# A change to a kernel

A Trainium2 kernel in raw Bass. Each change is traced through the code before it is run; then its result is given, and at the end why.

## The inputs

From the reference program:

~~~python
kernel_name = 'mk_decoder_preln_d1_seqx_r8_2d640b'
~~~

The reference program's inputs, by name, type and shape:

~~~text
x: float32 [8, 128, 512]
ctx_4096: float32 [8, 128, 512]
L0_attn_w_q: float32 [512, 4096]
L0_attn_w_k: float32 [512, 1024]
L0_attn_w_v: float32 [512, 1024]
L0_attn_w_o: float32 [4096, 512]
L0_ffn_gate_qweight: int32 [64, 1376]
L0_ffn_gate_scales: float16 [4, 1376]
L0_ffn_gate_zeros: int32 [4, 172]
L0_ffn_up_qweight: int32 [64, 1376]
L0_ffn_up_scales: float16 [4, 1376]
L0_ffn_up_zeros: int32 [4, 172]
L0_ffn_down_qweight: int32 [172, 512]
L0_ffn_down_scales: float16 [11, 512]
L0_ffn_down_zeros: int32 [11, 64]
~~~

## The kernel

This version passes the check below. Parts that the changes do not touch are left out, as marked.

~~~python
from contextlib import ExitStack
import concourse.bass as bass
from concourse import mybir
ALU = mybir.AluOpType
ACT = mybir.ActivationFunctionType
AX_X = mybir.AxisListType.X
F32 = mybir.dt.float32
F32R = mybir.dt.float32r
F16 = mybir.dt.float16
I32 = mybir.dt.int32
P = 128
EPS = 1e-5
MASKED = -1e30
NIBBLES = 8
PRIME = 2
def decoder_kernel(nc, x, ctx_in, w_q, w_k, w_v, w_o,
                   gate_q, gate_s, gate_z, up_q, up_s, up_z, down_q, down_s, down_z, out):
    NB, S, H = x.shape
    T = NB * S
    HC = H // P
    NG = w_k.shape[1] // P
    HG = w_q.shape[1] // w_k.shape[1]
    HALF = 512
    NH = T // HALF
    BH = HALF // S
    INTER = gate_q.shape[1]
    NT = (INTER + P - 1) // P
    SCALE = float(P) ** -0.5
    assert S == P and H == HALF and NH == 2 and HG == 4 and NG % 2 == 0
    HBLK = ["k", "v"] + [f"q{j}" for j in range(HG)]
    BLOCKS = [(u, 1) for u in HBLK] + [(u, 0) for u in HBLK]
# ... lines 32 to 41 stand in the diff
    with ExitStack() as stack:
        def sem(name):
            return stack.enter_context(nc.semaphore(name))
        def allocator(scope):
            return lambda name, shape, dt=F32: scope.enter_context(nc.sbuf_tensor(name, shape, dt))
        sb = allocator(stack)
        xacc = sb("xacc", [P, NB, H])
        xn = sb("xn", [P, 2, H])
# ... lines 50 to 62 left out
        f_w = sb("f_w", [P, 2, HC, P])
# ... lines 64 to 68 left out
        rowinv = sb("rowinv", [P, 2, HG])
# ... lines 70 to 72 left out
        xinv = sb("xinv", [P, 2])
        part_i = sb("part_i", [P, 1], I32)
# ... lines 75 to 82 stand in the diff
            xt_lo = sb("xt_lo", [P, HC, T], F32R)
            wq_hi = sb("wq_hi", [P, HG, HC, P], F32R)
            wq_lo = sb("wq_lo", [P, HG, HC, P], F32R)
# ... lines 86 to 93 left out
            wo_hi = sb("wo_hi", [P, HG, H], F32R)
            wo_lo = sb("wo_lo", [P, HG, H], F32R)
            qt = sb("qt", [P, HG, T])
            kt = sb("kt", [P, T])
            vt = sb("vt", [P, HALF])
            v_hi = sb("v_hi", [P, NB, P], F32R)
            v_lo = sb("v_lo", [P, NB, P], F32R)
            probs = sb("probs", [P, 2, HG, P])
            pt_hi = sb("pt_hi", [P, HG, P], F32R)
# ... lines 103 to 125 stand in the diff
        consts_pool = sem("consts_pool")
        consts_dve = sem("consts_dve")
# ... lines 128 to 134 left out
        ln_lo = [sem(f"ln_lo{i}") for i in range(3)]
        w_hi = sem("w_hi")
        w_lo = sem("w_lo")
        proj_done = sem("proj_done")
        proj_out = sem("proj_out")
        vt_done = sem("vt_done")
        vt_hi = sem("vt_hi")
        vt_lo = sem("vt_lo")
# ... lines 143 to 152 left out
        pv_done = sem("pv_done")
        athi_ready = sem("athi_ready")
# ... lines 155 to 160 stand in the diff
        xs_exp = sem("xs_exp")
        xs_inv = sem("xs_inv")
# ... lines 163 to 168 left out
        fw_ready = sem("fw_ready")
        fhi_ready = sem("fhi_ready")
        flo_ready = sem("flo_ready")
        gu_done = sem("gu_done")
        sig_ready = sem("sig_ready")
        gs_ready = sem("gs_ready")
        int_ready = sem("int_ready")
# ... lines 176 to 182 left out
        CTX_BLOCKS = NG * NBLK
        LAST = NG - 1
        ATT = NG * NB
        TILES = NB
        def weight(unit, raw=False):
# ... lines 188 to 193 left out
        def width(n):
            return min(P, INTER - n * P)
        block = stack.enter_context(nc.Block())
        @block.sync
        def _(sp):
# ... lines 199 to 223 left out
            def load_down(c):
# ... lines 225 to 228 left out
                sp.dma_start(f_s[0:w, r, 0].rearrange("p a b -> p (a b)"),
                             down_s[c:c + 1, :].to_broadcast([w, H])).then_inc(ld_f[r], 16)
                sp.dma_start(f_z[0:w, r, 0].rearrange("p a b -> p (a b)"),
                             down_z[c:c + 1, :].to_broadcast([w, H // NIBBLES])).then_inc(ld_f[r], 16)
            for b in range(NB):
                sp.dma_start(xacc[:, b, :], x[b]).then_inc(ld_x[b], 16)
                if b == BH - 1:
                    load_w("k", 0)
                    load_w("v", 0)
                    load_w("q", 0)
# ... lines 239 to 244 stand in the diff
                    sp.wait_ge(w_lo, before + 1)
                    load_w("k", g + 1)
                    sp.wait_ge(w_lo, before + 2)
                    load_w("v", g + 1)
                    sp.wait_ge(w_lo, before + 2 + HG)
# ... lines 250 to 257 stand in the diff
                load_ffn(n)
            for c in range(NT):
                done = 2 * (NT - 1) if c == 0 else 2 * NT + c - 1
                sp.wait_ge(fm_ready, done)
                sp.wait_ge(fw_ready, done)
                load_down(c)
            for b in range(NB):
                sp.wait_ge(y_ready, b + 1)
                sp.dma_start(out[b], xacc[:, b, :]).then_inc(stored, 16)
            sp.wait_ge(stored, 16 * NB)
        @block.tensor
        def _(pe):
            for s in (score_done, pt_done, pv_done, o_done, gu_done):
                pe.sem_inc(s, PRIME)
            def passes(dst, a_hi, a_lo, b_hi, b_lo, start, stop):
                pe.matmul(dst, a_hi, b_hi, start=start, stop=False)
                pe.matmul(dst, a_hi, b_lo, start=False, stop=False)
                return pe.matmul(dst, a_lo, b_hi, start=False, stop=stop)
            def turn_tile(bank, src):
                for c in range(HC):
                    mm = pe.transpose(psum[:, bank, c * P:(c + 1) * P], src[:, c * P:(c + 1) * P], ident[:])
                return mm
            def project(unit, n, bank):
                hi, lo = weight(unit)
                cols = slice(n * HALF, (n + 1) * HALF)
                for c in range(HC):
                    mm = passes(psum[:, bank, :], hi[:, c, :], lo[:, c, :], xt_hi[:, c, cols],
                                xt_lo[:, c, cols], c == 0, c == HC - 1)
                mm.then_inc(proj_done, 1)
            def turn_v():
                for k in range(BH):
                    mm = pe.transpose(psum[:, BK_VT, k * P:(k + 1) * P], vt[:, k * P:(k + 1) * P], ident[:])
                mm.then_inc(vt_done, 1)
            pe.wait_ge(consts_pool, 4)
            for b in range(NB):
# ... lines 293 to 296 left out
                if b >= BH:
                    i = b - BH
                    pe.wait_ge(ln_lo[0], max(BH, b - 1))
                    pe.wait_ge(w_lo, i + 1)
                    if i >= 2:
                        pe.wait_ge(proj_out, i - 1)
                    project(HBLK[i], 0, BK_PROJ[i % 2])
            pe.wait_ge(ln_lo[0], NB)
            pe.wait_ge(proj_out, 2)
            turn_v()
            for i in range(NB - BH, FIRST_BLOCKS):
# ... lines 308 to 350 stand in the diff
                for t in range(SLOTS):
                    if t < NB:
                        pe.wait_ge(masked, step + t + PRIME)
                        pe.wait_ge(proj_out, blocks + (0 if t < BH else len(HBLK)))
                        for j in range(HG):
                            mm = pe.matmul(psum[:, BK_S, j * P:(j + 1) * P],
                                           qt[:, j, t * P:(t + 1) * P], kt[:, t * P:(t + 1) * P],
                                           start=True, stop=True)
                        mm.then_inc(score_done, 1)
                    if 1 <= t <= NB:
                        u = t - 1
                        pe.wait_ge(prob_ready, step + u + 1)
                        pe.wait_ge(ptlo_ready, step + u + PRIME)
                        for j in range(HG):
                            mm = pe.transpose(psum[:, BK_T, j * P:(j + 1) * P], probs[:, u % 2, j, :], ident[:])
                        mm.then_inc(pt_done, 1)
                    if t in TURN_V and (more or TURN_V[t] == 1):
                        n = TURN_V[t]
                        i = BLOCKS.index(("v", n))
# ... lines 370 to 375 stand in the diff
                            continue
                        k = HBLK.index(unit)
                        pe.wait_ge(w_lo, g * UNITS + (k + 1 if n == 1 else FIRST_UNITS + HG + k + 1))
# ... lines 379 to 385 stand in the diff
                        pe.wait_ge(vt_lo, g * NH + (1 if u < BH else 2))
                        pe.wait_ge(atlo_ready, step + u + PRIME)
                        passes(psum[:, BK_PV, :], v_hi[:, u, :], v_lo[:, u, :],
# ... lines 389 to 437 stand in the diff
                                f_lo[0:w, r, m].rearrange("p a b -> p (a b)"), c == 0, c == NT - 1)
                    if c == NT - 1:
                        mm.then_inc(down_done, 1)
                if c < NT - 1:
                    mm.then_inc(gu_done, 1)
        @block.scalar
        def _(act):
# ... lines 445 to 450 left out
            def project_out(unit, n, bank):
                cols = slice(n * HALF, (n + 1) * HALF)
# ... lines 453 to 460 left out
            def normalise(b, k, dst):
                act.wait_ge(rstd_ready[k], b + 1)
                if b >= 2:
                    act.wait_ge(ln_turned[k], b - 1)
                act.activation(dst[:, b % 2, :], xacc[:, b, :], ACT.Identity, bias=shift[:, b:b + 1],
                               scale=rstd[:, b:b + 1]).then_inc(ln_ready[k], 1)
            for i in range(NB + 1):
# ... lines 468 to 473 left out
                if i >= BH + 2:
                    j = i - BH - 2
                    act.wait_ge(proj_done, j + 1)
                    project_out(HBLK[j], 0, BK_PROJ[j % 2])
            for i in range(NB - BH - 1, FIRST_BLOCKS):
                if i == 3:
                    act.wait_ge(vt_done, 1)
# ... lines 481 to 495 stand in the diff
                    if b >= 2:
                        act.wait_ge(xc_done, b - 1)
                    act.activation(xprobs[:, b % 2, :], psum[:, BK_XS, 0:P], ACT.Exp,
                                   bias=xneg[:, b % 2:b % 2 + 1], scale=SCALE,
# ... lines 500 to 515 stand in the diff
                    if 1 <= t <= NB:
                        u = t - 1
                        act.wait_ge(pt_done, step + u + 1 + PRIME)
                        act.wait_ge(pv_done, step + u + PRIME)
                        act.copy(pt_hi[:], psum[:, BK_T, :].rearrange("p (a b) -> p a b", a=HG)
                                 ).then_inc(pthi_ready, 1)
                    if t < NB:
                        act.wait_ge(neg_ready, step + t + 1)
# ... lines 524 to 528 left out
                    if t in TURN_V and (more or TURN_V[t] == 1):
                        n = TURN_V[t]
# ... lines 531 to 536 stand in the diff
                            continue
                        act.wait_ge(proj_done, blocks + i + 1)
                        if unit == "v":
                            act.wait_ge(vt_done, g * NH + (2 - n))
                        else:
# ... lines 542 to 548 stand in the diff
                        act.wait_ge(o_done, step + u - 1 + PRIME)
# ... lines 550 to 556 stand in the diff
                                act.wait_ge(ld_w["o"], g * 16 + 16)
                                act.wait_ge(o_done, step + PRIME)
                            split_first(unit)
                        elif more:
                            act.wait_ge(ld_w[unit[0]], g * 16 + 32)
                            act.wait_ge(proj_done, blocks + BLOCKS.index((unit, 1)) + 1)
                            split_first(unit)
            with act.Fori(0, LAST) as g:
# ... lines 565 to 577 stand in the diff
                act.copy(f_hi[:, r, m, :, 0:w], f_w[:, m, :, 0:w]).then_inc(fhi_ready, 1)
            def tile_weights(n, r, w):
                for m in range(2):
                    weight_first(n * 2 + m, r, m, n * 2 + m - 3, w)
            def down_weights(c):
                w, r, m = width(c), (NT + c) % 2, (c // 2) % 2
                act.wait_ge(fw_ready, 2 * NT + c + 1)
                act.wait_ge(gu_done, (2 * (NT - 2 + c % 2) + m + 1 if c < 4 else 2 * NT + c - 3) + PRIME)
                act.copy(f_hi[0:w, r, m], f_w[0:w, c % 2]).then_inc(fhi_ready, 1)
            def inner(n, r, w):
                act.wait_ge(gu_done, n * 2 + 1 + PRIME)
                act.wait_ge(int_ready, n + PRIME)
                gate = psum[0:w, 4 * r:4 * r + 2, :].rearrange("p a b -> p (a b)")
                act.activation(f_sig[0:w, :], gate, ACT.Sigmoid).then_inc(sig_ready, 1)
            def inner_first(n, w):
# ... lines 593 to 601 stand in the diff
            for n in range(NT - 3, NT):
                inner(n, n % 2, width(n))
                if n + 1 < NT:
                    tile_weights(n + 1, (n + 1) % 2, width(n + 1))
# ... lines 606 to 616 left out
        def _(pool):
# ... lines 618 to 634 left out
            def inverse_deviation(b, k):
                v, r, n = vareps[:, b:b + 1], rstd[:, b:b + 1], newton[:, b:b + 1]
                pool.wait_ge(var_ready[k], b + 1)
                after(pool.tensor_scalar(v, meanvar[:, b, 1:2], EPS, 1.0, ALU.add, ALU.mult))
                after(pool.tensor_tensor(r, v, halfneg[:], ALU.pow))
                after(pool.tensor_tensor(n, r, r, ALU.mult))
                after(pool.tensor_tensor(n, n, v, ALU.mult))
                after(pool.tensor_scalar(n, n, -0.5, 1.5, ALU.mult, ALU.add))
                after(pool.tensor_tensor(r, r, n, ALU.mult))
                pool.tensor_scalar(shift[:, b:b + 1], meanvar[:, b, 0:1], r, -1.0, ALU.mult,
                                   ALU.mult).then_inc(rstd_ready[k], 1)
# ... lines 646 to 655 left out
            def group(g, more):
                step, n = g * NB, 0
                for t in range(SLOTS):
                    if t < NB:
                        pool.wait_ge(inv_ready, step + t + 1)
                        pool.tensor_tensor(probs[:, t % 2], probs[:, t % 2],
                                           rowinv[:, t % 2, :].unsqueeze(2).to_broadcast([P, HG, P]),
                                           ALU.mult).then_inc(prob_ready, 1)
                    for unit in SPLIT.get(t, ()):
# ... lines 665 to 682 stand in the diff
                                   ALU.mult).then_inc(fw_ready, 1)
            def second(unit, m, r, w):
                pool.wait_ge(fhi_ready, unit + 1)
                pool.tensor_tensor(f_lo[:, r, m, :, 0:w], f_w[:, m, :, 0:w],
                                   f_hi[:, r, m, :, 0:w].bitcast(F32), ALU.subtract).then_inc(flo_ready, 1)
            with pool.Fori(0, LAST) as g:
                group(g, True)
# ... lines 690 to 699 stand in the diff
                    scaled(n * 2 + m, m, r, w)
                for m in range(2):
                    second(n * 2 + m, m, r, w)
            def down_weights(c):
                w, r, unit, m = width(c), (NT + c) % 2, 2 * NT + c, c % 2
                pool.wait_ge(fm_ready, unit + 1)
                pool.wait_ge(flo_ready, unit - 1)
                pool.tensor_tensor(f_w[0:w, m], f_m[0:w, m], f_s[0:w, r, 0], ALU.mult).then_inc(fw_ready, 1)
                pool.wait_ge(fhi_ready, unit + 1)
                k = (c // 2) % 2
                pool.tensor_tensor(f_lo[0:w, r, k], f_w[0:w, m], f_hi[0:w, r, k].bitcast(F32),
                                   ALU.subtract).then_inc(flo_ready, 1)
            def inner_second(n, w):
                pool.wait_ge(inthi_ready, n + 1)
                at = bass.ds(n, 1)
# ... lines 715 to 723 stand in the diff
                if n + 1 < NT:
                    tile_weights(n + 1, (n + 1) % 2, width(n + 1))
                else:
                    down_weights(0)
                inner_second(n, width(n))
# ... lines 729 to 731 left out
        def _(dve):
# ... lines 733 to 739 left out
            def count(b, k):
                after(dve.bn_stats(stats[:, b, :], xacc[:, b, :]))
                dve.bn_aggr(meanvar[:, b, :], stats[:, b, :]).then_inc(var_ready[k], 1)
            def tile_second(b, k, hi, lo, bank):
                dve.wait_ge(ln_hi[k], b + 1)
                cols = slice(b * P, (b + 1) * P)
                dve.tensor_tensor(lo[:, :, cols], psum[:, bank, :].rearrange("p (c t) -> p c t", c=HC),
                                  hi[:, :, cols].bitcast(F32), ALU.subtract).then_inc(ln_lo[k], 1)
# ... lines 748 to 756 left out
            def v_second(n):
                dve.tensor_tensor(v_lo[:, n * BH:(n + 1) * BH, :],
                                  psum[:, BK_VT, :].rearrange("p (a b) -> p a b", a=BH),
                                  v_hi[:, n * BH:(n + 1) * BH, :].bitcast(F32),
                                  ALU.subtract).then_inc(vt_lo, 1)
            dve.wait_ge(vt_hi, 1)
            v_second(0)
            def cross_max(t):
                b = t - AT_SIM
                if 0 <= b < NB:
                    r = slice(b % 2, b % 2 + 1)
                    dve.wait_ge(xs_done, b + 1)
# ... lines 769 to 777 stand in the diff
                    r = slice(b % 2, b % 2 + 1)
                    dve.wait_ge(xs_exp, b + 1)
                    dve.reciprocal(xinv[:, r], xsum[:, r]).then_inc(xs_inv, 1)
# ... lines 781 to 788 stand in the diff
                                      ALU.add).then_inc(x_added, 1)
                    dve.wait_ge(x_added, b + 1)
# ... lines 791 to 797 stand in the diff
                        dve.wait_ge(pt_done, step + t - 1 + PRIME)
                        dve.tensor_tensor(probs[:, r], psum[:, BK_S, :].rearrange("p (a b) -> p a b", a=HG),
                                          causal[:].unsqueeze(1).to_broadcast([P, HG, P]),
                                          ALU.add).then_inc(masked, 1)
                        dve.wait_ge(masked, step + t + 1 + PRIME)
                        dve.tensor_reduce(rowmax[:, r, :], probs[:, r], AX_X, ALU.max).then_inc(maxed, 1)
                        dve.wait_ge(maxed, step + t + 1)
                        dve.tensor_scalar(negmax[:, r, :], rowmax[:, r, :], -SCALE, None,
                                          ALU.mult).then_inc(neg_ready, 1)
                    if 1 <= t <= NB:
                        u = t - 1
                        dve.wait_ge(pthi_ready, step + u + 1)
                        dve.tensor_tensor(pt_lo[:], psum[:, BK_T, :].rearrange("p (a b) -> p a b", a=HG),
# ... lines 811 to 826 stand in the diff
                    if 1 <= t <= NB:
                        u = t - 1
                        dve.wait_ge(athi_ready, step + u + 1)
# ... lines 830 to 841 stand in the diff
            def unpack(m, r, w, loads, unit, group_step, free, down=False):
                dve.wait_ge(ld_f[r], loads)
                if down:
                    q, z = f_q[0:w, r, 0], f_z[0:w, r, 0].rearrange("p a b -> p (a b)")
                    zn, dst = f_zn[0:w].rearrange("p a b -> p (a b)"), f_m[0:w, m]
                    zb = z.unsqueeze(2).to_broadcast([w, H // NIBBLES, NIBBLES])
                    zo = zn.rearrange("p (a b) -> p a b", b=NIBBLES)
                    sh = z_shift[0:w].unsqueeze(1).to_broadcast([w, H // NIBBLES, NIBBLES])
                    zn = f_zn[0:w]
                    rows = w
                else:
                    zw = w // NIBBLES
                    q, z = f_q[:, r, m, :, 0:w], f_z[:, r, m, :, 0:zw]
                    zn, dst = f_zn[:, :, 0:w], f_m[:, m, :, 0:w]
                    zb = z.unsqueeze(3).to_broadcast([P, HC, zw, NIBBLES])
                    zo = zn.rearrange("p c (a b) -> p c a b", b=NIBBLES)
                    sh = z_shift[:].unsqueeze(1).unsqueeze(1).to_broadcast([P, HC, zw, NIBBLES])
                    rows = P
                if free:
                    dve.wait_ge(fm_ready, unit)
                dve.tensor_scalar(q, q, q_shift[0:rows, 0:1], 15, ALU.logical_shift_right,
                                  ALU.bitwise_and).then_inc(fq_step, 1)
                dve.tensor_tensor(zo, zb, sh, ALU.logical_shift_right).then_inc(fq_step, 1)
                dve.wait_ge(fq_step, group_step + 2)
                dve.tensor_scalar(zn, zn, 15, None, ALU.bitwise_and).then_inc(fq_step, 1)
                dve.wait_ge(fq_step, group_step + 3)
                if not isinstance(unit, int) or unit >= 2:
                    dve.wait_ge(fw_ready, unit - 1)
                dve.scalar_tensor_tensor(dst, q, -1.0, zn, ALU.add, ALU.subtract).then_inc(fm_ready, 1)
# ... lines 871 to 882 stand in the diff
            def down_weights(c):
                r = (NT + c) % 2
                tiles = (NT + 1 - r) // 2
                loads = tiles * TILE_LOADS + (c // 2 + 1) * DOWN_LOADS
                unpack(c % 2, r, width(c), loads, 2 * NT + c, 6 * NT + 3 * c, True, down=True)
            def inner(n, r, w):
                gate = psum[0:w, 4 * r:4 * r + 2, :].rearrange("p a b -> p (a b)")
                up = psum[0:w, 4 * r + 2:4 * r + 4, :].rearrange("p a b -> p (a b)")
                dve.wait_ge(sig_ready, n + 1)
                dve.tensor_tensor(f_sig[0:w, :], gate, f_sig[0:w, :], ALU.mult).then_inc(gs_ready, 1)
                dve.wait_ge(gs_ready, n + 1)
# ... lines 894 to 903 stand in the diff
                    tile_weights(n + 2, n % 2, width(n + 2), (n + 2) // 2)
                else:
                    down_weights(n + 2 - NT)
                inner(n, n % 2, width(n))
            for c in range(2, NT):
# ... lines 909 to 931 left out
~~~

## The check

Each version is built for the chip and then run in the instruction-level simulator with its race detector on. The run must end, and the outputs must be finite and agree with the reference within bounds. A version can fail by a data race, a semaphore race, a deadlock, NaN or inf, wrong values, a read of memory that it has not written, or a refusal by the build. The simulator fills memory that was never written with NaN and refuses most reads of bytes that still belong to an earlier tile.

## Change 1, to the kernel above

~~~diff
--- before.py
+++ after.py
@@ -32,10 +32,15 @@
     NBLK = len(BLOCKS)
     FILL = {0: [0, 1], 1: [2, 3], 2: [4], 3: [5], 4: [6], 5: [7], 6: [8], 7: [9], 8: [10], 9: [11]}
     TURN_V = {1: 1, 6: 0}
-    CTX_FILL = {4: [0, 1, 2, 3], 5: [4, 5, 6, 7]}
+    CTX_FILL = {t: (2 * (t - 2), 2 * (t - 2) + 1) for t in range(2, 2 + NB // 2)}
     SLOTS = NB + 2
-    AT_NORM2, AT_SIM, AT_CONTEXT, AT_NORM3, AT_SECOND3 = 4, 5, 6, 7, 8
-    ALL_SLOTS = NB + AT_SECOND3
+    AT_NORM2, AT_SIM, AT_NORM3 = 3, 4, 6
+    ALL_SLOTS = NB + AT_NORM3
+    EARLY = 4
+    EARLY_TILES = 2
+    EARLY_UNPACK = {1: 0, 2: 1, 3: 2, 4: 3}
+    EARLY_SCALE = {2: 0, 3: 1, 5: 2, 6: 3}
+    EARLY_SECOND = {4: 0, 5: 1, 6: 2, 7: 3}
     SPLIT = {0: ["o0", "o1"], 1: ["o2", "o3"], 2: ["k"], 3: ["v"], 4: ["q0"], 5: ["q1"], 6: ["q2"], 7: ["q3"]}
     FIRST_UNITS = len(HBLK)
     UNITS = len(HBLK) + HG
@@ -75,8 +80,11 @@
         q_shift = sb("q_shift", [P, 1], I32)
         z_shift = sb("z_shift", [P, NIBBLES], I32)
         psum = stack.enter_context(nc.psum_tensor("psum", [P, 8, HALF], F32))
-        BK_S, BK_T, BK_PV, BK_O, BK_VT, BK_PROJ = 0, 1, 2, 3, 4, (5, 6)
-        BK_XT, BK_XS, BK_XC, BK_FT = BK_VT, 7, 5, 6
+        BK_S, BK_T, BK_PV, BK_O, BK_VT, BK_PROJ = 0, 2, 4, 6, 1, (3, 5)
+        BK_XT, BK_XS, BK_XC, BK_FT = BK_VT, 7, 3, 5
+        CTX_BANK = [BK_XS] * 4 + [BK_FT] * 4
+        def gate_up_bank(r, m, h):
+            return 4 * r + 2 * m + h
         with ExitStack() as scope:
             sb = allocator(scope)
             xt_hi = sb("xt_hi", [P, HC, T], F32R)
@@ -103,23 +111,24 @@
             pt_lo = sb("pt_lo", [P, HG, P], F32R)
             at_hi = sb("at_hi", [P, 2, HG, P], F32R)
             at_lo = sb("at_lo", [P, 2, HG, P], F32R)
+            cx = sb("cx", [P, NB, H])
         with ExitStack() as scope:
             sb = allocator(scope)
-            cx = sb("cx", [P, NB, H])
-            cxt = sb("cxt", [P, HC, T])
-            query_t = sb("query_t", [P, 2, HC, P])
-            xprobs = sb("xprobs", [P, 2, P])
-        with ExitStack() as scope:
-            sb = allocator(scope)
-            int_hi = sb("int_hi", [P, NT, T], F32R)
             ft_hi = sb("ft_hi", [P, HC, T], F32R)
             ft_lo = sb("ft_lo", [P, HC, T], F32R)
-            int_lo = sb("int_lo", [P, NT, T], F32R)
             f_hi = sb("f_hi", [P, 2, 2, HC, P], F32R)
             f_lo = sb("f_lo", [P, 2, 2, HC, P], F32R)
+            with ExitStack() as cross_scope:
+                sb = allocator(cross_scope)
+                cxt = sb("cxt", [P, HC, T])
+                query_t = sb("query_t", [P, 2, HC, P])
+                xprobs = sb("xprobs", [P, 2, P])
+            sb = allocator(scope)
             f_sig = sb("f_sig", [P, T])
             f_int = sb("f_int", [P, T])
             y16 = sb("y16", [P, 2, H], F16)
+            int_hi = sb("int_hi", [P, NT, T], F32R)
+            int_lo = sb("int_lo", [P, NT, T], F32R)
         ld_x = [sem(f"ld_x{b}") for b in range(NB)]
         ld_w = {k: sem(f"ld_w{k}") for k in "qkvo"}
         ld_cx = sem("ld_cx")
@@ -155,6 +164,8 @@
         atlo_ready = sem("atlo_ready")
         o_done = sem("o_done")
         o_added = sem("o_added")
+        cx_turned = sem("cx_turned")
+        cx_out = sem("cx_out")
         xs_done = sem("xs_done")
         xs_max = sem("xs_max")
         xs_neg = sem("xs_neg")
@@ -239,6 +250,7 @@
             load_w("o", 0)
             load_ffn(0)
             load_ffn(1)
+            sp.dma_start(cx[:], ctx_in.rearrange("b c s -> c b s")).then_inc(ld_cx, 16)
             for g in range(NG):
                 before = g * UNITS + (0 if g == 0 else HG)
                 if g + 1 < NG:
@@ -250,8 +262,6 @@
                     load_w("q", g + 1)
                     sp.wait_ge(w_lo, g * UNITS + FIRST_UNITS + HG)
                     load_w("o", g + 1)
-            sp.wait_ge(proj_done, CTX_BLOCKS)
-            sp.dma_start(cx[:], ctx_in.rearrange("b c s -> c b s")).then_inc(ld_cx, 16)
             for n in range(2, NT):
                 sp.wait_ge(fm_ready, 2 * (n - 1))
                 sp.wait_ge(fw_ready, 2 * (n - 1))
@@ -308,43 +318,63 @@
                 pe.wait_ge(w_lo, i + 1)
                 pe.wait_ge(proj_out, i - 1)
                 project(HBLK[i], 0, BK_PROJ[i % 2])
-            def cross_first(t):
-                for b in CTX_FILL.get(t, ()):
+            def out_heads(g, u):
+                step = g * NB
+                pe.wait_ge(atlo_ready, step + u + 1 + PRIME)
+                pe.wait_ge(w_lo, g * UNITS + FIRST_UNITS + HG)
+                pe.wait_ge(o_added, step + u + PRIME)
+                for j in range(HG):
+                    mm = passes(psum[:, BK_O, :], at_hi[:, u % 2, j, :], at_lo[:, u % 2, j, :],
+                                wo_hi[:, j, :], wo_lo[:, j, :], j == 0, j == HG - 1)
+                mm.then_inc(o_done, 1)
+            def turn_context(t, k):
+                if t in CTX_FILL:
+                    b = CTX_FILL[t][k]
                     if b == 0:
                         pe.wait_ge(ld_cx, 16)
-                    pe.wait_ge(proj_out, CTX_BLOCKS + b - 1)
-                    turn_tile(BK_PROJ[b % 2], cx[:, b, :]).then_inc(proj_done, 1)
+                    elif CTX_BANK[b] == CTX_BANK[b - 1]:
+                        pe.wait_ge(cx_out, b)
+                    else:
+                        pe.wait_ge(proj_out, CTX_BLOCKS)
+                    turn_tile(CTX_BANK[b], cx[:, b, :]).then_inc(cx_turned, 1)
+            def cross_scores(t):
                 b = t - AT_SIM
                 if 0 <= b < NB:
                     pe.wait_ge(ln_hi[1], b + 1)
-                    pe.wait_ge(proj_out, CTX_BLOCKS + b + 1)
+                    pe.wait_ge(cx_out, max(b + 1, CTX_BANK.index(BK_FT)))
                     if b >= 1:
                         pe.wait_ge(xs_exp, b)
                     for c in range(HC):
                         mm = pe.matmul(psum[:, BK_XS, 0:P], query_t[:, b % 2, c, :],
                                        cxt[:, c, b * P:(b + 1) * P], start=(c == 0), stop=(c == HC - 1))
                     mm.then_inc(xs_done, 1)
+            def turn_queries(t):
                 b = t - AT_NORM2
                 if 0 <= b < NB:
                     pe.wait_ge(ln_ready[1], b + 1)
                     if b >= 1:
                         pe.wait_ge(ln_hi[1], b)
+                    else:
+                        pe.wait_ge(vt_lo, NG * NH)
                     turn_tile(BK_XT, xn[:, b % 2, :]).then_inc(ln_turned[1], 1)
-            def cross_second(t):
-                b = t - AT_CONTEXT
+            def cross_output(t):
+                b = t - AT_SIM
                 if 0 <= b < NB:
                     pe.wait_ge(xs_prob, b + 1)
                     if b == 0:
-                        pe.wait_ge(proj_out, CTX_BLOCKS + NB)
+                        pe.wait_ge(proj_out, CTX_BLOCKS)
                     else:
                         pe.wait_ge(x_added, b)
                     pe.matmul(psum[:, BK_XC, :], xprobs[:, b % 2, :], cx[:, b, :],
                               start=True, stop=True).then_inc(xc_done, 1)
+            def turn_third(t):
                 b = t - AT_NORM3
                 if 0 <= b < NB:
                     pe.wait_ge(ln_ready[2], b + 1)
                     if b >= 1:
                         pe.wait_ge(ln_lo[2], b)
+                    else:
+                        pe.wait_ge(cx_out, NB)
                     turn_tile(BK_FT, xm[:, b % 2, :]).then_inc(ln_turned[2], 1)
             def group(g, more):
                 step, blocks = g * NB, g * NBLK + FIRST_BLOCKS
@@ -370,6 +400,8 @@
                         pe.wait_ge(proj_out, blocks + i + 1)
                         pe.wait_ge(vt_lo, g * NH + (2 - n))
                         turn_v()
+                    if not more:
+                        turn_context(t, 0)
                     for i in FILL[t]:
                         unit, n = BLOCKS[i]
                         if n == 0 and not more:
@@ -379,7 +411,10 @@
                         pe.wait_ge(proj_out, blocks + i - 1)
                         project(unit, n, BK_PROJ[i % 2])
                     if not more:
-                        cross_first(t)
+                        cross_scores(t)
+                        if t >= EARLY:
+                            out_heads(g, t - 2)
+                        turn_queries(t)
                     if 1 <= t <= NB:
                         u = t - 1
                         pe.wait_ge(ptlo_ready, step + u + 1 + PRIME)
@@ -389,49 +424,59 @@
                                pt_hi[:].rearrange("p a b -> p (a b)"), pt_lo[:].rearrange("p a b -> p (a b)"),
                                True, True).then_inc(pv_done, 1)
                     if not more:
-                        cross_second(t)
-                    if t >= 2:
-                        u = t - 2
-                        pe.wait_ge(atlo_ready, step + u + 1 + PRIME)
-                        pe.wait_ge(w_lo, g * UNITS + FIRST_UNITS + HG)
-                        pe.wait_ge(o_added, step + u + PRIME)
-                        for j in range(HG):
-                            mm = passes(psum[:, BK_O, :], at_hi[:, u % 2, j, :], at_lo[:, u % 2, j, :],
-                                        wo_hi[:, j, :], wo_lo[:, j, :], j == 0, j == HG - 1)
-                        mm.then_inc(o_done, 1)
+                        turn_context(t, 1)
+                        cross_output(t)
+                        turn_third(t)
+                    if t >= 2 and (more or t < EARLY):
+                        out_heads(g, t - 2)
             with pe.Fori(0, LAST) as g:
                 group(g, True)
             group(LAST, False)
+            def gate_up(n, r, w, m, h):
+                pe.wait_ge(flo_ready, n * 2 + m + 1)
+                for c in range(HC):
+                    cols = slice(h * HALF, (h + 1) * HALF)
+                    mm = passes(psum[0:w, gate_up_bank(r, m, h), :], f_hi[:, r, m, c, 0:w],
+                                f_lo[:, r, m, c, 0:w], ft_hi[:, c, cols], ft_lo[:, c, cols],
+                                c == 0, c == HC - 1)
+                if h == NH - 1:
+                    mm.then_inc(gu_done, 1)
+            def inner_tile(n, r, w):
+                pe.wait_ge(int_ready, n + PRIME - 1)
+                for m in range(2):
+                    for h in range(NH):
+                        gate_up(n, r, w, m, h)
             for t in range(SLOTS, ALL_SLOTS):
-                cross_first(t)
-                cross_second(t)
+                cross_scores(t)
+                turn_queries(t)
+                k = t - SLOTS
+                if k == 0:
+                    pe.wait_ge(ln_lo[2], BH)
+                    pe.wait_ge(o_added, ATT + PRIME)
+                if k < EARLY_TILES * 2:
+                    gate_up(k // 2, k // 2, P, k % 2, 0)
+                cross_output(t)
+                turn_third(t)
             pe.wait_ge(ln_lo[2], NB)
-            def gate_up(n, r, w):
+            for n in range(EARLY_TILES):
                 for m in range(2):
-                    pe.wait_ge(flo_ready, n * 2 + m + 1)
-                    if m == 0:
-                        pe.wait_ge(int_ready, n + PRIME - 1)
-                    for h in range(NH):
-                        for c in range(HC):
-                            cols = slice(h * HALF, (h + 1) * HALF)
-                            mm = passes(psum[0:w, 4 * r + 2 * m + h, :], f_hi[:, r, m, c, 0:w],
-                                        f_lo[:, r, m, c, 0:w], ft_hi[:, c, cols], ft_lo[:, c, cols],
-                                        c == 0, c == HC - 1)
-                    mm.then_inc(gu_done, 1)
-            with pe.Fori(0, (NT - 3) // 2) as pair:
+                    gate_up(n, n, P, m, 1)
+            with pe.Fori(0, (NT - 3 - EARLY_TILES) // 2) as pair:
                 for r in range(2):
-                    gate_up(pair * 2 + r, r, P)
+                    inner_tile(pair * 2 + EARLY_TILES + r, r, P)
             for n in range(NT - 3, NT):
-                gate_up(n, n % 2, width(n))
+                inner_tile(n, n % 2, width(n))
+            last_r = (NT - 1) % 2
+            free_last = [gate_up_bank(last_r, m, h) for h in range(NH) for m in range(2)]
+            free_first = [b for b in range(NB) if b not in free_last]
             for c in range(NT):
                 w, r, m = width(c), (NT + c) % 2, (c // 2) % 2
                 pe.wait_ge(flo_ready, 2 * NT + c + 1)
                 pe.wait_ge(intlo_ready, c + 1 + PRIME)
-                for k in range(NB):
-                    b = (k + BH) % NB if c == 0 else k
-                    if c == 0 and k == 0:
+                for b in free_first + free_last if c == 0 else range(NB):
+                    if c == 0 and b == free_first[0]:
                         pe.wait_ge(int_ready, NT - 1 + PRIME)
-                    if c == 0 and b == 0:
+                    if c == 0 and b == free_last[0]:
                         pe.wait_ge(int_ready, NT + PRIME)
                     mm = passes(psum[:, b, :], int_hi[0:w, c, b * P:(b + 1) * P], int_lo[0:w, c, b * P:(b + 1) * P],
                                 f_hi[0:w, r, m].rearrange("p a b -> p (a b)"),
@@ -481,15 +526,13 @@
                     v_first(0)
                 act.wait_ge(proj_done, i + 1)
                 project_out(HBLK[i], 0, BK_PROJ[i % 2])
-            def cross_first(t):
-                b = t - AT_NORM2
-                if 0 <= b < NB:
-                    normalise(b, 1, xn)
-                for b in CTX_FILL.get(t, ()):
-                    act.wait_ge(proj_done, CTX_BLOCKS + b + 1)
+            def context_first(t, k):
+                if t in CTX_FILL:
+                    b = CTX_FILL[t][k]
+                    act.wait_ge(cx_turned, b + 1)
                     act.copy(cxt[:, :, b * P:(b + 1) * P],
-                             psum[:, BK_PROJ[b % 2], :].rearrange("p (c t) -> p c t", c=HC)
-                             ).then_inc(proj_out, 1)
+                             psum[:, CTX_BANK[b], :].rearrange("p (c t) -> p c t", c=HC)).then_inc(cx_out, 1)
+            def cross_exp(t):
                 b = t - AT_SIM
                 if 0 <= b < NB:
                     act.wait_ge(xs_neg, b + 1)
@@ -500,16 +543,24 @@
                                    accum_out=xsum[:, b % 2:b % 2 + 1]).then_inc(xs_exp, 1)
                 b = t - AT_NORM2
                 if 0 <= b < NB:
+                    normalise(b, 1, xn)
+            def queries_out(t):
+                b = t - AT_NORM2
+                if 0 <= b < NB:
                     act.wait_ge(ln_turned[1], b + 1)
                     if b >= 2:
                         act.wait_ge(xs_done, b - 1)
                     act.copy(query_t[:, b % 2], psum[:, BK_XT, :].rearrange("p (c t) -> p c t", c=HC)
                              ).then_inc(ln_hi[1], 1)
-            def cross_second(t):
+            def third(t):
                 b = t - AT_NORM3
                 if 0 <= b < NB:
                     normalise(b, 2, xm)
                     tile_first(b, 2, ft_hi, BK_FT)
+            def early_first(unit):
+                act.wait_ge(fw_ready, unit + 1)
+                act.wait_ge(proj_done, CTX_BLOCKS)
+                act.copy(f_hi[:, unit // 2, unit % 2], f_w[:, unit % 2]).then_inc(fhi_ready, 1)
             def group(g, more):
                 step, blocks = g * NB, g * NBLK + FIRST_BLOCKS
                 for t in range(SLOTS):
@@ -531,6 +582,8 @@
                         act.wait_ge(vt_done, g * NH + (3 - n))
                         act.wait_ge(pv_done, step + (0 if n == 1 else BH) + PRIME)
                         v_first(n)
+                    if not more:
+                        context_first(t, 0)
                     for i in FILL[t]:
                         unit, n = BLOCKS[i]
                         if n == 0 and not more:
@@ -542,7 +595,8 @@
                             act.wait_ge(score_done, step + (0 if n == 1 else BH) + PRIME)
                         project_out(unit, n, BK_PROJ[i % 2])
                     if not more:
-                        cross_first(t)
+                        cross_exp(t)
+                        queries_out(t)
                     if 1 <= t <= NB:
                         u = t - 1
                         act.wait_ge(pv_done, step + u + 1 + PRIME)
@@ -550,7 +604,10 @@
                         act.copy(at_hi[:, u % 2], psum[:, BK_PV, :].rearrange("p (a b) -> p a b", a=HG)
                                  ).then_inc(athi_ready, 1)
                     if not more:
-                        cross_second(t)
+                        context_first(t, 1)
+                        third(t)
+                        if t in EARLY_SECOND:
+                            early_first(EARLY_SECOND[t])
                     for unit in SPLIT.get(t, ()):
                         if unit[0] == "o":
                             if unit == "o0":
@@ -565,13 +622,9 @@
                 group(g, True)
             group(LAST, False)
             for t in range(SLOTS, ALL_SLOTS):
-                cross_first(t)
-                cross_second(t)
-                if t == SLOTS:
-                    act.wait_ge(o_done, ATT + PRIME)
-                    for m in range(2):
-                        act.wait_ge(fw_ready, m + 1)
-                        act.copy(f_hi[:, 0, m], f_w[:, m]).then_inc(fhi_ready, 1)
+                cross_exp(t)
+                queries_out(t)
+                third(t)
             def weight_first(unit, r, m, before, w):
                 act.wait_ge(fw_ready, unit + 1)
                 act.wait_ge(gu_done, before + PRIME)
@@ -593,9 +646,14 @@
                 act.wait_ge(int_ready, n + 1 + PRIME)
                 act.copy(int_hi[0:w, bass.ds(n, 1), :].rearrange("p a b -> p (a b)"),
                          f_int[0:w, :]).then_inc(inthi_ready, 1)
-            with act.Fori(0, (NT - 3) // 2) as pair:
+            inner(0, 0, P)
+            tile_weights(2, 0, P)
+            inner_first(0, P)
+            inner(1, 1, P)
+            inner_first(1, P)
+            with act.Fori(0, (NT - 3 - EARLY_TILES) // 2) as pair:
                 for r in range(2):
-                    n = pair * 2 + r
+                    n = pair * 2 + EARLY_TILES + r
                     inner(n, r, P)
                     tile_weights(n + 1, 1 - r, P)
                     inner_first(n, P)
@@ -665,18 +723,23 @@
                         if unit[0] == "o" or more:
                             n += 1
                             split_second(unit, g * UNITS + FIRST_UNITS + n)
-                    if not more and t == 3:
-                        scaled(0, 0, 0, P)
-                        scaled(1, 1, 0, P)
                     if not more:
                         cross(t)
+                        if t in EARLY_SECOND:
+                            unit = EARLY_SECOND[t]
+                            second(unit, unit % 2, unit // 2, P)
+                        if t in EARLY_SCALE:
+                            unit = EARLY_SCALE[t]
+                            if unit >= 2:
+                                pool.wait_ge(flo_ready, unit - 1)
+                            scaled(unit, unit % 2, unit // 2, P)
             def cross(t):
+                b = t - AT_NORM3 + 1
+                if 0 <= b < NB:
+                    inverse_deviation(b, 2)
                 b = t - AT_NORM2 + 1
                 if 0 <= b < NB:
                     inverse_deviation(b, 1)
-                b = t - AT_CONTEXT
-                if 0 <= b < NB:
-                    inverse_deviation(b, 2)
             def scaled(unit, m, r, w):
                 pool.wait_ge(fm_ready, unit + 1)
                 pool.tensor_tensor(f_w[:, m, :, 0:w], f_m[:, m, :, 0:w], f_s[:, r, m, :, 0:w],
@@ -690,10 +753,6 @@
             group(LAST, False)
             for t in range(SLOTS, ALL_SLOTS):
                 cross(t)
-                if t == SLOTS:
-                    pool.wait_ge(o_done, ATT + PRIME)
-                    second(0, 0, 0, P)
-                    second(1, 1, 0, P)
             def tile_weights(n, r, w):
                 for m in range(2):
                     pool.wait_ge(flo_ready, n * 2 + m - 1)
@@ -715,9 +774,12 @@
                 pool.tensor_tensor(int_lo[0:w, at, :].rearrange("p a b -> p (a b)"), f_int[0:w, :],
                                    int_hi[0:w, at, :].rearrange("p a b -> p (a b)").bitcast(F32),
                                    ALU.subtract).then_inc(intlo_ready, 1)
-            with pool.Fori(0, (NT - 3) // 2) as pair:
+            tile_weights(2, 0, P)
+            inner_second(0, P)
+            inner_second(1, P)
+            with pool.Fori(0, (NT - 3 - EARLY_TILES) // 2) as pair:
                 for r in range(2):
-                    n = pair * 2 + r
+                    n = pair * 2 + EARLY_TILES + r
                     tile_weights(n + 1, 1 - r, P)
                     inner_second(n, P)
             for n in range(NT - 3, NT):
@@ -769,9 +831,6 @@
                     dve.tensor_reduce(xmax[:, r], psum[:, BK_XS, 0:P], AX_X, ALU.max).then_inc(xs_max, 1)
                     dve.wait_ge(xs_max, b + 1)
                     dve.tensor_scalar(xneg[:, r], xmax[:, r], -SCALE, None, ALU.mult).then_inc(xs_neg, 1)
-                b = t - AT_SECOND3
-                if 0 <= b < NB:
-                    tile_second(b, 2, ft_hi, ft_lo, BK_FT)
             def cross_inverse(t):
                 b = t - AT_SIM
                 if 0 <= b < NB:
@@ -781,8 +840,20 @@
                     dve.wait_ge(xs_inv, b + 1)
                     dve.tensor_scalar(xprobs[:, b % 2, :], xprobs[:, b % 2, :], xinv[:, r], None,
                                       ALU.mult).then_inc(xs_prob, 1)
+            def third_second(t):
+                b = t - AT_NORM3
+                if 0 <= b < NB:
+                    tile_second(b, 2, ft_hi, ft_lo, BK_FT)
+            def add_heads(g, u):
+                dve.wait_ge(o_done, g * NB + u + 1 + PRIME)
+                dve.tensor_tensor(xacc[:, u, :], psum[:, BK_O, :], xacc[:, u, :],
+                                  ALU.add).then_inc(o_added, 1)
+            def add_and_count(g, u):
+                add_heads(g, u)
+                dve.wait_ge(o_added, g * NB + u + 1 + PRIME)
+                count(u, 1)
             def cross_last(t):
-                b = t - AT_CONTEXT
+                b = t - AT_NORM3 + 1
                 if 0 <= b < NB:
                     dve.wait_ge(xc_done, b + 1)
                     dve.tensor_tensor(xacc[:, b, :], psum[:, BK_XC, :], xacc[:, b, :],
@@ -791,7 +862,7 @@
                     count(b, 2)
             def group(g, more):
                 step = g * NB
-                for t in range(SLOTS + 1):
+                for t in range(SLOTS + 1 if more else SLOTS):
                     if t < NB:
                         r = t % 2
                         dve.wait_ge(score_done, step + t + 1 + PRIME)
@@ -811,16 +882,20 @@
                                           pt_hi[:].bitcast(F32), ALU.subtract).then_inc(ptlo_ready, 1)
                     if not more:
                         cross_max(t)
-                    if t >= 3:
-                        u = t - 3
-                        dve.wait_ge(o_done, step + u + 1 + PRIME)
-                        dve.tensor_tensor(xacc[:, u, :], psum[:, BK_O, :], xacc[:, u, :],
-                                          ALU.add).then_inc(o_added, 1)
+                    if t >= 3 and (more or t < EARLY):
+                        add_heads(g, t - 3)
                     if t < NB:
                         dve.wait_ge(exp_done, step + t + 1)
                         dve.reciprocal(rowinv[:, t % 2, :], rowsum[:, t % 2, :]).then_inc(inv_ready, 1)
                     if not more:
                         cross_inverse(t)
+                        if t > AT_SIM:
+                            cross_last(t)
+                        if t == EARLY - 1:
+                            dve.wait_ge(o_added, step + t - 2 + PRIME)
+                            count(t - 3, 1)
+                        if t >= EARLY:
+                            add_and_count(g, t - 2)
                     if t in TURN_V and (more or TURN_V[t] == 1):
                         dve.wait_ge(vt_hi, g * NH + (3 - TURN_V[t]))
                         v_second(TURN_V[t])
@@ -830,12 +905,12 @@
                         dve.tensor_tensor(at_lo[:, u % 2], psum[:, BK_PV, :].rearrange("p (a b) -> p a b", a=HG),
                                           at_hi[:, u % 2].bitcast(F32), ALU.subtract).then_inc(atlo_ready, 1)
                     if not more:
-                        if t >= 3:
-                            dve.wait_ge(o_added, step + t - 2 + PRIME)
-                            count(t - 3, 1)
-                        cross_last(t)
-                        if t in (1, 2):
-                            unpack(t - 1, 0, P, TILE_LOADS, t - 1, 3 * (t - 1), t > 1)
+                        if t == EARLY - 1:
+                            add_and_count(g, t - 2)
+                        third_second(t)
+                        if t in EARLY_UNPACK:
+                            unit = EARLY_UNPACK[t]
+                            unpack(unit % 2, unit // 2, P, TILE_LOADS, unit, 3 * unit, unit > 0)
             dve.wait_ge(consts_dve, 1)
             TILE_LOADS = 16 * 2 * (HC + 2)
             DOWN_LOADS = 16 * 3
@@ -871,12 +946,15 @@
             with dve.Fori(0, LAST) as g:
                 group(g, True)
             group(LAST, False)
-            for t in range(SLOTS + 1, ALL_SLOTS + 1):
+            for t in range(SLOTS, ALL_SLOTS):
                 cross_max(t)
                 cross_inverse(t)
                 cross_last(t)
-            for m in range(2):
-                unpack(m, 1, P, TILE_LOADS, 2 + m, 6 + 3 * m, True)
+                third_second(t)
+                k = t - SLOTS
+                if k < 4:
+                    unpack(k % 2, k // 2, P, 2 * TILE_LOADS, 4 + k, 3 * (4 + k), True)
+            assert ALL_SLOTS - SLOTS == 4
             def tile_weights(n, r, w, uses):
                 for m in range(2):
                     unpack(m, r, w, uses * TILE_LOADS + TILE_LOADS, n * 2 + m, n * 6 + 3 * m, True)
@@ -894,10 +972,12 @@
                 dve.wait_ge(gu_done, n * 2 + 2 + PRIME)
                 dve.wait_ge(intlo_ready, n + PRIME)
                 dve.tensor_tensor(f_int[0:w, :], up, f_sig[0:w, :], ALU.mult).then_inc(int_ready, 1)
-            with dve.Fori(0, (NT - 3) // 2) as pair:
+            for n in range(EARLY_TILES):
+                inner(n, n, P)
+            with dve.Fori(0, (NT - 3 - EARLY_TILES) // 2) as pair:
                 for r in range(2):
-                    n = pair * 2 + r
-                    tile_weights(n + 2, r, P, pair + 1)
+                    n = pair * 2 + EARLY_TILES + r
+                    tile_weights(n + 2, r, P, pair + 2)
                     inner(n, r, P)
             for n in range(NT - 3, NT):
                 if n + 2 < NT:
~~~

### Trace

1. The diff, in order.
- Constants: context turns move to slots 2 to 5, AT_NORM2/SIM/NORM3 become 3/4/6, and the EARLY tables are new.
- PSUM: S0 T2 PV4 O6 VT/XT1 PROJ(3,5) XC3 FT5 XS7, with CTX_BANK 7 then 5.
- SBUF: `cx` joins the attention scope. ft, f_hi and f_lo come first in the later scope. cxt, query_t and xprobs are nested and reused by f_sig and later buffers.
- Semaphores: cx_turned and cx_out.
- SP: cx is loaded early.
- PE: out_heads, the cross pieces, early half-tiles and a new down bank order.
- ACT, Pool, DVE: matching moves, tiles 0 and 1 prepared inside the last group, and loops that start at tile 2.

2. Overlay in KiB from the scope base: xt_hi 0-16, xt_lo 16-32, wq_hi 32-40, wq_lo 40-48. The lines after them are left out; wo_hi, wo_lo, qt and the rest follow. Later scope: ft_hi 0-16, ft_lo 16-32, f_hi 32-40, f_lo 40-48, cxt 48-64, query_t 64-68, xprobs 68-69. `early_first` writes f_hi over wq_hi after `act.wait_ge(proj_done, CTX_BLOCKS)`. The count is 6 first blocks, 12 per looped group and 6 in the last, which is 12·NG, so every projection is complete. Pool's f_lo follows fhi_ready. ft_hi starts at slot 6, past slot 3 where block 5 is projected.

3. Does cxt, written at slot 2, hit a live weight while q2 and q3 are still to project (FILL[2]=[4], FILL[3]=[5])? Those read 0-48 only. The k and v projections (blocks 0 and 1) precede the turn on PE, and the Trainium skill (TensorE) says matmuls complete in program order; cx_turned carries that to ACT. What sits at 48-69 is in left-out lines. Eight lines fit k/v hi and lo (8 KiB) plus raw q, k, v, o (20 KiB), which puts wo_hi at 76. Raw o could matter only if it lay below 64, and no printed line shows that. xprobs comes after PE's `w_lo` wait in out_heads(0).

4. Space. The first scope grows by 16 KiB. Its former partner already held int_hi, int_lo, ft and f, so the maximum grows by less if NT is large. The base sizes are partly left out, so no total can be formed.

5. Context turns. b=0 waits ld_cx. b=1..3 wait cx_out≥b on bank 7. b=4 waits `proj_out, CTX_BLOCKS` before bank 5, whose last user is block 5. Each cx_out wait names a copy that ACT issues one position earlier: context_first(t,0) comes before FILL and context_first(t,1) after at_hi, with PE in matching order. Scores b=0 wait cx_out≥max(1,4), so bank 7 is drained; b=4 waits 5. turn_third b=0 waits cx_out 8 before using bank 5. cross_output b=0 waits proj_out for bank 3. XT takes bank 1 after vt_lo≥NG·2: one initial increment, two per looped group and one last give exactly 2·NG.

6. Is there a cycle around slot 3? Pool in slot 2 waits for var_ready[1]≥1, which comes from DVE slot 3, `count(t - 3, 1)`. DVE needs o_done for tile 0 (PE, end of slot 2), score 3 and the exp of tile 3. PE's transposes of tile 2 need prob_ready 3, which Pool sent before blocking. Count(0) runs, Pool sends rstd, ACT normalises, and PE turns queries 0. PE then reaches out_heads(1), and DVE's at_lo(2) comes before add_and_count(1). Pool scales unit 0, and DVE's unit 2 unpack at slot 3 waits fw_ready≥1. No cycle there.

7. Middle slots 4 and 5. PE: scores(0) need ln_hi 1 and cx_out 4, both from ACT slot 3. out_heads(2) needs atlo for tile 2 (DVE slot 3) and o_added for tile 1. DVE slot 4: max waits xs_done; inverse waits xs_exp, which ACT issues before queries_out; then add_and_count(2). Slot 5: cross_last(0) needs xc_done 1 from PE slot 4; Pool's inverse_deviation(0,2) follows it, as DVE does cross_last before add_and_count(3). Pool's order in `cross` (2 first, then 1) matches. A third-norm start at slot 6 uses rstd_ready[2] from slot 5.

8. Early FFN units. f_w[0] is rewritten by unit 2 at slot 5 after flo_ready≥1 (second(0), slot 4), and f_w[1] by unit 3 at slot 6 after flo_ready≥2. Units 2 and 3 use r=1 with one TILE_LOADS. ACT's early_first(3) at slot 7 needs fw_ready 4 from Pool slot 6. SP's reload of r=0 waits fm and fw ≥2, and of r=1 ≥4.

9. Does the tail unpack deadlock? DVE unit 6 (t=12) waits fw_ready≥5, while Pool scales unit 4 only after its tail loop. Pool's last blocking entry is b=7, k=2 at t=12, fed by DVE cross_last(7), which precedes unpack(6). Then tile_weights(2) scales 4 and 5 before either `second`; that meets units 6 and 7 (≥6). Units 4 and 5 need 3 and 4, already present. The load count 2·TILE_LOADS is each r's second tile.

10. Early half-tiles at t=10..13 use banks 4r+2m = 0, 2, 4, 6: S, T, PV, O. PE waits `o_added, ATT + PRIME`; o_done for tile 7 came after atlo 8, so all DVE and ACT readers of 0, 2 and 4 are done, and the add itself drained 6. Columns 0-511 need ln_lo[2]≥4, sent by DVE at t=9. Banks 1, 3, 5 and 7 wait for ln_lo[2]≥8, which lies behind every x_added and exp. gu_done rises only at h=1, so its readers see both halves.

11. Steady loop. PE tile 2 waits int_ready≥3, one real increment past PRIME, so banks 0-3 are read. ACT weight_first(4) waits gu_done 1+PRIME, tile 0 gate. DVE inner(1) waits intlo for tile 0, reached through ACT inner_first(0) and Pool inner_second(0). Loop tile n=2 unpacks tile 4 with loads (0+2+1)·TILE_LOADS, its third use of r=0. The loop covers n=2..NT-4 for odd NT, as the old one needed. f_sig over cxt starts after gu_done, hence after the last scores.

12. Down projection: NT odd gives last_r 0, free_last [0,2,1,3] and free_first 4..7. The first wait, NT-1, frees banks 4-7 and the second, NT, frees 0-3. All eight are covered, each accumulated with its own start.

13. No printed line yields a fault. The riskiest new access is cxt and xprobs over the weight region during the last group, closed for k and v by PE order plus cx_turned, with left-out allocation lines as residual risk, and SBUF space next. The forecast is a pass.

Verdict before the run: it passes the check (chance of passing: 80 in 100).

### Result

The version passed the check.

## Why change 1 passed

A near version deadlocked:

~~~text
DeadlockException: Deadlock detected!
simulate(): machine quiescent with 49 timeline(s) still parked — deadlock:
  core 0 I-1254: parked on SemWait { wait: SyncWait { sync_type: semaphore, id: 156, ant_name: Some("o_added"), wait_mode: sem_ge_imm, wait_value: Some(60), wait_reg: None }, receive_overhead_ns: 29 }
  core 0 I-147: parked on SemWait { wait: SyncWait { sync_type: semaphore, id: 171, ant_name: Some("fw_ready"), wait_mode: sem_ge_imm, wait_value: Some(2), wait_reg: None }, receive_overhead_ns: 0 }
[cut]
~~~

From that version to this one (the hunks that bear on the fault; 3 others are left out):

~~~diff
--- before.py
+++ after.py
@@ -849,4 +849,8 @@
                 dve.tensor_tensor(xacc[:, u, :], psum[:, BK_O, :], xacc[:, u, :],
                                   ALU.add).then_inc(o_added, 1)
+            def add_and_count(g, u):
+                add_heads(g, u)
+                dve.wait_ge(o_added, g * NB + u + 1 + PRIME)
+                count(u, 1)
             def cross_last(t):
                 b = t - AT_NORM3 + 1
@@ -888,10 +892,9 @@
                         if t > AT_SIM:
                             cross_last(t)
-                        if EARLY - 1 <= t < SLOTS:
-                            if t >= EARLY:
-                                add_heads(g, t - 2)
-                            dve.wait_ge(o_added, step + t - (1 if t >= EARLY else 2) + PRIME)
-                            for b in range(t - 2 if t > EARLY else t - 3, t - 1 if t >= EARLY else t - 2):
-                                count(b, 1)
+                        if t == EARLY - 1:
+                            dve.wait_ge(o_added, step + t - 2 + PRIME)
+                            count(t - 3, 1)
+                        if t >= EARLY:
+                            add_and_count(g, t - 2)
                     if t in TURN_V and (more or TURN_V[t] == 1):
                         dve.wait_ge(vt_hi, g * NH + (3 - TURN_V[t]))
@@ -903,4 +906,6 @@
                                           at_hi[:, u % 2].bitcast(F32), ALU.subtract).then_inc(atlo_ready, 1)
                     if not more:
+                        if t == EARLY - 1:
+                            add_and_count(g, t - 2)
                         third_second(t)
                         if t in EARLY_UNPACK:
~~~

The place most easily broken is the hand-over of head output at slot 4. The loops add tile `t - 3` below `EARLY` and tile `t - 2` from there on. Slot 3 adds tile 0 and slot 4 adds tile 2, so tile 1 needs an extra add. This version has it at the end of slot 3: `if t == EARLY - 1: add_and_count(g, t - 2)`.

The near version lacked it. `o_added >= 60` fits step 56, u = 2 in `pe.wait_ge(o_added, step + u + PRIME)`, so I-1254 is likely PE's `out_heads(g, 2)`. After tile 0 the count is 59. DVE's next add was `add_heads(g, 2)`, which waits o_done >= 61, and only that same blocked PE call gives it. Each waits on the other. Pool meanwhile needs count 1 before `scaled` of unit 1, so fw_ready stays at 1; I-147 is likely SP's wait for 2 before the third tile's load.

Now the slot 3 add waits o_done >= 60, given by `out_heads(g, 1)`, which PE issues in slot 3 after needing only o_added >= 59. The add brings o_added to 60, PE passes, and count 1 releases Pool. The rule comes from the code: every awaited increment must be issued by something that does not itself wait behind the waiter.

On a chip. No chip run of this version is shown, and a pass in the simulator leaves that open.

The trace in hindsight. The forecast was right. Steps 6 and 7 come nearest to the deciding point. Step 7 says `out_heads(2)` needs "o_added for tile 1" without naming who performs that add, but step 6 had already placed it: `add_and_count(1)`, which is `add_and_count(g, t - 2)` at t = 3, after at_lo(2). The two steps together cover the deciding add, though the trace never joins them or says that the change of lag makes this extra add necessary. Steps 2 and 3 rested on left-out allocation lines, step 4 formed no total, and steps 11 and 12 assumed an odd NT. The pass settles these doubts for the simulator and the build: the overlay of `cxt` and `xprobs`, the space, and the tail `unpack` order.

To carry over. When a software-pipelined loop changes its lag part way (here from `t - 3` to `t - 2`), list the tile handled in each slot across the switch, and check that each semaphore count awaited there has an issuer not blocked behind that same wait.
